# A change to a kernel

A Trainium2 kernel in Tile. Each change is traced through the code before it is run; then its result is given, and at the end why.

## The inputs

From the reference program:

~~~python
kernel_name = 'mk_conv_preact_d2_conv_nhwc96_8543c6'
~~~

The reference program's inputs, by name, type and shape:

~~~text
x: float32 [16, 64, 64, 96]
L0_conv_W1: float32 [384, 96]
L0_conv_b1: float32 [384]
L0_conv_W2: float32 [96, 384]
L0_conv_b2: float32 [96]
L0_conv_coef: float32 [384, 3]
L1_conv_in_proj_w: float32 [384, 96]
L1_conv_conv_w: float32 [192, 1, 3, 3]
L1_conv_conv_b: float32 [192]
L1_conv_x_proj_weight: float32 [4, 38, 192]
L1_conv_dt_projs_weight: float32 [4, 192, 6]
L1_conv_dt_projs_bias: float32 [4, 192]
L1_conv_A_logs: float32 [768, 16]
L1_conv_Ds: float32 [768]
L1_conv_out_norm_w: float32 [192]
L1_conv_out_norm_b: float32 [192]
L1_conv_out_proj_w: float32 [96, 192]
~~~

## The kernel

This version passes the check below. Parts that the changes do not touch are left out, as marked.

~~~python
from contextlib import ExitStack
import numpy as np
import concourse.bass as bass
import concourse.tile as tile
from concourse import mybir
from concourse._compat import with_exitstack
F32 = mybir.dt.float32
AF = mybir.ActivationFunctionType
ALU = mybir.AluOpType
AX = mybir.AxisListType
PSUM = bass.MemoryType.PSUM
C = 96
HW = 64
L = HW * HW
UPS = 100
PP = 25
PG = 5
HB = 3
DI = 2 * C
NS = 16
ND = 4
RANK = 6
T = 1024
NT = L // T
NQ = 4
QT = T // NQ
TB = 512
GEPS = 1e-5
NEPS = 1e-5
BOTH = "natural_log_exp_and_others"
WAIT = -1
VEC = -2
LIGHT = -3
FILL = -4
# ... lines 35 to 39 left out
):
    nc = tc.nc
    B = x.shape[0]
    const = ctx.enter_context(tc.tile_pool(name="const", bufs=1))
    dram = ctx.enter_context(tc.tile_pool(name="dram", bufs=2, space=bass.MemoryType.DRAM))
    dimg = ctx.enter_context(tc.tile_pool(name="dimg", bufs=3, space=bass.MemoryType.DRAM))
    def load(src, name):
        t = const.tile(list(src.shape), F32, name=name)
        nc.sync.dma_start(out=t, in_=src)
        return t
# ... lines 50 to 62 left out
    zwt_s = const.tile([C, DI], F32, name="zwt_s")
    nc.sync.dma_start(out=zwt_s, in_=inpt[:, DI:2 * DI])
    half_s = const.tile([128, 128], F32, name="half_s")
    nc.vector.tensor_scalar(half_s, ident_s, 0.5, None, ALU.mult)
    nc.vector.tensor_scalar(dtw_s, dtw_s, 0.5, None, ALU.mult)
    one_s = const.tile([128, 1], F32, name="one_s")
    nc.gpsimd.memset(one_s, 1.0)
    eps_g = const.tile([128, 1], F32, name="eps_g")
    nc.gpsimd.memset(eps_g, GEPS)
    eps_n = const.tile([128, 1], F32, name="eps_n")
    nc.gpsimd.memset(eps_n, NEPS)
    mean_s = const.tile([128, C], F32, name="mean_s")
    nc.gpsimd.memset(mean_s, 1.0 / DI)
    w2c_s = const.tile([128, HB, C], F32, name="w2c_s")
    mt_s = const.tile([C, C], F32, name="mt_s")
    cb_s = const.tile([C, 1], F32, name="cb_s")
    wtap_s = const.tile([C, 9, DI], F32, name="wtap_s")
    pd_s = const.tile([128, 2, DI], F32, name="pd_s")
    ow_s = const.tile([128, 2, C], F32, name="ow_s")
    ob_s = const.tile([128, 2, C], F32, name="ob_s")
    ro_s = const.tile([128, C], F32, name="ro_s")
    with tc.tile_pool(name="setup", bufs=1) as sp, tc.tile_pool(name="setup_ps", bufs=1, space=PSUM) as spp:
        w1_r = sp.tile([128, HB, C], F32, name="w1_r")
        nc.sync.dma_start(out=w1_r, in_=w1)
        w2_r = sp.tile([128, HB, C], F32, name="w2_r")
        nc.sync.dma_start(out=w2_r, in_=w2t)
        cf = sp.tile([128, HB, 3], F32, name="cf")
        nc.sync.dma_start(out=cf, in_=coef)
        b2_r = sp.tile([C, 1], F32, name="b2_r")
        nc.sync.dma_start(out=b2_r, in_=b2)
        w2c1 = sp.tile([128, HB, C], F32, name="w2c1")
        cv = sp.tile([128, HB], F32, name="cv")
# ... lines 95 to 100 left out
        m_ps = spp.tile([C, C], F32, name="m_ps")
# ... lines 102 to 104 left out
        cb_ps = spp.tile([C, 1], F32, name="cb_ps")
# ... lines 106 to 108 left out
        inx = sp.tile([C, DI], F32, name="inx")
        nc.sync.dma_start(out=inx, in_=inpt[:, 0:DI])
        cw = sp.tile([C, 9, DI], F32, name="cw")
        nc.sync.dma_start(out=cw, in_=convw.partition_broadcast(C))
# ... lines 113 to 116 left out
        dsk_r = sp.tile([128, 2, ND], F32, name="dsk_r")
        nc.sync.dma_start(out=dsk_r, in_=dsk)
        dsum = sp.tile([128, 2], F32, name="dsum")
        nc.vector.tensor_reduce(dsum, dsk_r, AX.X, ALU.add)
        nc.vector.memset(dsum[0:64, 1:2], 1.0)
        on_r = sp.tile([128, 2, 2], F32, name="on_r")
        nc.sync.dma_start(out=on_r[:, :, 0], in_=onw)
        nc.sync.dma_start(out=on_r[:, :, 1], in_=onb)
        op_r = sp.tile([128, 2, C], F32, name="op_r")
# ... lines 126 to 131 left out
        nc.vector.tensor_copy(ob_s[64:128, 1, 0:64], ident_s[64:128, 64:128])
        nc.vector.memset(ro_s, 0.0)
        nc.vector.tensor_copy(ro_s[0:C, :], ident_s[0:C, 0:C])
        nc.vector.tensor_copy(ro_s[C:128, 64:C], ident_s[C:128, C:128])
    b16 = ctx.enter_context(tc.tile_pool(name="b16", bufs=1))
    b18 = ctx.enter_context(tc.tile_pool(name="b18", bufs=1))
    b2p = ctx.enter_context(tc.tile_pool(name="b2", bufs=12))
    small = ctx.enter_context(tc.tile_pool(name="small", bufs=1))
    lin = const.tile([C, C], F32, name="lin")
    banks = []
    put_off, beating = [], []
    def later(*args, **kwargs):
        if beating:
            put_off.append((args, kwargs))
        else:
            nc.sync.dma_start(*args, **kwargs)
    def send(kept=0):
        while len(put_off) > kept:
            args, kwargs = put_off.pop(0)
            nc.sync.dma_start(*args, **kwargs)
    def bank(shape, name):
        return banks[-1].tile(shape, F32, name=name, tag="bank")
    def piece(shape, name):
        return b2p.tile(shape, F32, name=name, tag="piece")
    def parts(out, in_, n=4, start=nc.sync.dma_start):
        step = L // n
        for i in range(n):
            start(out=out[:, step * i:step * i + step], in_=in_[:, step * i:step * i + step])
    def norm(xt, s=None):
        if s is None:
            s = small.tile([C, 8], F32, name="gs")
            for t in range(8):
                junk = piece([C, TB], "junk")
                nc.scalar.activation(junk, xt[:, TB * t:TB * t + TB], AF.Identity, accum_out=s[:, t:t + 1])
                if t < 7:
                    yield LIGHT
        m_ps = bank([C, 8], "m_ps")
        nc.tensor.matmul(m_ps, lhsT=gmask_s, rhs=s, start=True, stop=True)
        yield
        junk8 = small.tile([C, 8], F32, name="junk8")
        nmean = small.tile([C, 1], F32, name="nmean")
        nc.scalar.activation(junk8, m_ps, AF.Identity, scale=-1.0, accum_out=nmean)
        s2 = small.tile([C, 8], F32, name="gs2")
        for t in range(8):
            junk = piece([C, TB], "junk")
            nc.scalar.activation(
                junk, xt[:, TB * t:TB * t + TB], AF.Square, bias=nmean, accum_out=s2[:, t:t + 1]
            )
            if t < 7:
                yield LIGHT
        v_ps = bank([C, 8], "v_ps")
        nc.tensor.matmul(v_ps, lhsT=gmask_s, rhs=s2, start=True, stop=True)
        yield
        var = small.tile([C, 1], F32, name="var")
        nc.scalar.activation(junk8, v_ps, AF.Identity, accum_out=var)
        rg = small.tile([C, 1], F32, name="rg")
        nc.scalar.activation(var, var, AF.Ln, bias=eps_g[0:C])
        nc.scalar.activation(rg, var, AF.Exp, scale=-0.5)
        nb = small.tile([C, 1], F32, name="nb")
        nc.scalar.activation(nb, nmean, AF.Identity, scale=rg)
        return rg, nb
    def front(mi):
        x_h = x[mi]
        made = image[mi] = {
            "xs": dimg.tile([3, 128, L], F32, name="xs_d"),
            "z": dimg.tile([DI, L], F32, name="z_d"),
            "x1": dimg.tile([C, L], F32, name="x1_d"),
        }
        xt = b16.tile([C, L], F32, name="xt", tag="b16")
        for i in range(4):
            cols = slice(L // 4 * i, L // 4 * (i + 1))
            nc.sync.dma_start(out=xt[:, cols], in_=xc[mi][:, cols])
            if i % 2:
                yield
        rg, nb = yield from norm(xt)
        lin_ps = bank([C, C], "lin_ps")
        nc.scalar.activation(lin_ps, mt_s, AF.Identity, scale=rg)
        k_ps = bank([C, 1], "k_ps")
        nc.tensor.matmul(k_ps, lhsT=mt_s, rhs=nb, start=True, stop=True)
        def fetch_x(cg):
            xr = []
            for i in range(2):
                t = piece([128, 8, HW], "xr")
                for a in range(2):
                    c0 = 48 * a + 16 * cg + 8 * i
                    nc.sync.dma_start(out=t[64 * a:64 * a + 64], in_=x_h[:, c0:c0 + 8, :])
                xr.append(t)
            return xr
        asked = [fetch_x(0), fetch_x(1)]
        yield VEC
        shift = small.tile([C, 1], F32, name="shift")
        nc.vector.tensor_add(shift, k_ps, cb_s)
        nc.vector.tensor_add(lin, lin_ps, ident_s[0:C, 0:C])
        s_d = dram.tile([UPS, HW, C], F32, name="s_d")
        def widen(t1, g):
            ps = bank([C, PG, UPS], "xu_ps")
            for p in range(PG):
                nc.tensor.matmul(
                    ps[:, p, :], lhsT=t1[:, PG * g + p, :], rhs=up_s[0:HW, :], start=True, stop=True
                )
            return ps
        def normed(ps):
            xu = piece([C, PG, UPS], "xu")
            nc.scalar.activation(xu, ps, AF.Identity, scale=rg, bias=nb)
            return xu
        t2 = []
        def narrow():
            d_ps = bank([128, PG * C], "d_ps")
            for a in range(2):
                nc.tensor.matmul(
                    d_ps[64 * a:64 * a + 64], lhsT=down_s, rhs=t2[a].rearrange("q p c -> q (p c)"),
                    start=True, stop=True, skip_group_check=True,
                )
            t2.clear()
            return d_ps
        def stow(sd, row):
            for a in range(2):
                later(
                    out=s_d[row + PG * a:row + PG * a + PG].rearrange("p j c -> j p c"),
                    in_=sd[64 * a:64 * a + 64].rearrange("j (p c) -> j p c", c=C),
                )
        def keep_o(o_ps):
            t2.append(piece([UPS, PG, C], "t2"))
            nc.scalar.copy(t2[-1], o_ps)
# ... lines 256 to 271 left out
        for p0 in range(0, UPS, PP):
            t1 = b18.tile([HW, PP, C], F32, name="t1", tag="b18")
# ... lines 274 to 291 left out
            for g in range(PP // PG):
# ... lines 293 to 295 left out
                def grow(j):
                    h_ps.append(bank([128, PG * UPS], "h_ps"))
                    nc.tensor.matmul(
                        h_ps[j], lhsT=w1t_s[:, 128 * j:128 * (j + 1)],
                        rhs=xu.rearrange("c p q -> c (p q)"), start=True, stop=True,
                    )
                def square(j):
                    hsq.append(piece([128, PG * UPS], "hsq"))
                    nc.scalar.activation(hsq[j], h_ps[j], AF.Square, bias=b1_s[:, j:j + 1])
# ... lines 305 to 311 left out
                if more:
                    xu_ps = widen(t1, g + 1)
                elif p0 + PP < UPS:
                    asked += [fetch_x(0), fetch_x(1)]
                yield
# ... lines 317 to 320 left out
                for p in range(PG):
                    for j in range(HB):
# ... lines 323 to 325 left out
                        )
                if len(t2) == 2:
                    rows.append(row - 2 * PG)
                    d_ps = narrow()
                yield
        empty(p0)
        rows.append(row - PG)
        d_ps = narrow()
        yield
        empty(p0)
        def fetch_s(first, n):
            t = b18.tile([UPS, n, C], F32, name="s", tag="b18")
            for k in range(0, n, 8):
                nc.sync.dma_start(out=t[:, k:k + 8, :], in_=s_d[:, first + k:first + k + 8, :])
            return t, first
        JS = 40
        yield
        send()
        s, s_first = fetch_s(0, JS)
        for _ in range(2):
            yield
        x1 = xt
        x1v = x1.rearrange("c (h w) -> c h w", w=HW)
        sums = small.tile([C, 8], F32, name="gs")
        done = {}
        def put(j0):
            nc.scalar.activation(
                x1v[:, :, j0:j0 + 8], done.pop(j0).rearrange("c w h -> c h w"), AF.Identity, bias=shift,
                accum_out=sums[:, j0 // 8:j0 // 8 + 1],
            )
        for j0 in range(0, HW, 8):
            if j0 - 16 in done:
                put(j0 - 16)
            if j0 == JS:
                s, s_first = fetch_s(JS, HW - JS)
                for _ in range(2):
                    yield
            done[j0] = bank([C, 8, HW], "e_ps")
            nc.tensor.matmul(
                done[j0].rearrange("c w h -> c h w"), lhsT=lin, rhs=x1v[:, :, j0:j0 + 8], start=True, stop=False,
                skip_group_check=True,
            )
            for j in range(8):
                nc.tensor.matmul(
                    done[j0][:, j, :], lhsT=s[:, j0 + j - s_first, :], rhs=down_s, start=False, stop=True,
                    skip_group_check=True,
                )
            yield LIGHT
        for j0 in sorted(done):
            put(j0)
        parts(made["x1"], x1, start=later)
        rg, nb = yield from norm(x1, sums)
        xgp = b18.tile([C, HW + 2, HW + 2], F32, name="xgp", tag="b18")
        for edge in (xgp[:, 0, :], xgp[:, HW + 1, :], xgp[:, 1:HW + 1, 0], xgp[:, 1:HW + 1, HW + 1]):
            nc.vector.memset(edge, 0.0)
        for t in range(8):
            nc.scalar.activation(
                xgp[:, 8 * t + 1:8 * t + 9, 1:HW + 1],
                x1[:, TB * t:TB * t + TB].rearrange("c (h w) -> c h w", w=HW), AF.Identity, scale=rg, bias=nb,
            )
            yield LIGHT
        for i, n, tiles, both in ((1, 64, 4, 4), (0, 128, 8, 0)):
            col = b16.tile([128, tiles * TB], F32, name="col", tag="b16")
            halves = [(n * k, t0) for k, t0 in enumerate((0, both)[:128 // n])]
            turned = None
            def turn(t, row, z):
                nc.scalar.copy(
                    col.rearrange("c (w h) -> c w h", w=HW)[:, :, 8 * t:8 * t + 8],
                    row.rearrange("c (h w) -> c w h", w=HW),
                )
                for p, t0 in halves:
                    cols = slice(TB * (t + t0), TB * (t + t0) + TB)
                    nc.sync.dma_start(out=made["xs"][2 * i, 0:n, cols], in_=row[p:p + n])
                    nc.sync.dma_start(out=made["z"][128 * i:128 * i + n, cols], in_=z[p:p + n])
            for t in range(tiles):
                c_ps = bank([128, 8, HW], "c_ps")
                if turned is not None:
                    turn(*turned)
                for tap in range(9):
                    dy, dx = divmod(tap, 3)
                    for p, t0 in halves:
                        h0 = 8 * (t + t0) + dy
                        nc.tensor.matmul(
                            c_ps[p:p + n], lhsT=wtap_s[:, tap, 128 * i:128 * i + n],
                            rhs=xgp[:, h0:h0 + 8, dx:dx + HW], start=(tap == 0), stop=(tap == 8),
                            skip_group_check=True,
                        )
                    if tap in (3, 7):
                        yield
                z_ps = bank([128, 8, HW], "z_ps")
                for p, t0 in halves:
                    h0 = 8 * (t + t0) + 1
                    nc.tensor.matmul(
                        z_ps[p:p + n], lhsT=zwt_s[:, 128 * i:128 * i + n], rhs=xgp[:, h0:h0 + 8, 1:HW + 1],
                        start=True, stop=True, skip_group_check=True,
                    )
                yield WAIT
                row, z = piece([128, TB], "row"), piece([128, TB], "z")
                nc.scalar.activation(row, c_ps.rearrange("c h w -> c (h w)"), AF.Silu, bias=convb_s[:, i:i + 1])
                nc.scalar.activation(z, z_ps.rearrange("c h w -> c (h w)"), AF.Silu)
                nc.scalar.preload_act_table_set(BOTH)
                turned = t, row, z
                yield
            turn(*turned)
            if i == 0:
                parts(made["xs"][1], col, start=later)
            else:
                for p, t0 in halves:
                    to = made["xs"][2, 64:128, :].rearrange("c (w h) -> c w h", h=HW)
                    for w0 in range(0, HW, 16):
                        later(
                            out=to[:, w0:w0 + 16, 8 * t0:8 * t0 + 32],
                            in_=col[p:p + n].rearrange("c (w h) -> c w h", w=HW)[:, w0:w0 + 16, :],
                        )
    def finish(mi):
        y_d, xs_d, z_d, x1_d = (image[mi][k] for k in ("y", "xs", "z", "x1"))
        ycol = [b18.tile([128, L], F32, name="ycol0", tag="b18"), b16.tile([64, L], F32, name="ycol1", tag="b16")]
        send()
        for i in range(3):
            for half in range(2):
                cols = slice(L // 4 * (2 * i + half), L // 4 * (2 * i + half + 1))
                if i < 2:
                    nc.sync.dma_start(out=ycol[0][:, cols], in_=y_d[1, 0:128, cols])
                else:
                    cols = slice(L // 2 * half, L // 2 * half + L // 2)
                    nc.sync.dma_start(out=ycol[1][:, cols], in_=y_d[1, 128:DI, cols])
            yield
        def fetch_y(t):
            cols = slice(TB * t, TB * t + TB)
            y0, u0, yu = piece([128, TB], "y0"), piece([128, TB], "u0"), piece([128, TB], "yu")
            nc.sync.dma_start(out=y0, in_=y_d[0, 0:128, cols])
            nc.sync.dma_start(out=u0, in_=xs_d[0, :, cols])
            nc.sync.dma_start(out=yu[0:64], in_=y_d[0, 128:DI, cols])
            nc.sync.dma_start(out=yu[64:128], in_=xs_d[2, 0:64, cols])
            return y0, u0, yu
        def centre(t, ob, n):
            oc = slice(128 * ob, 128 * ob + n)
            y_ps = bank([n, 8, HW], "yc")
            y0, u0, yu = into
            for i, (w, of) in enumerate(((pmat_s[:, 0, oc], y0), (pd_s[:, 0, oc], u0), (pd_s[:, 1, oc], yu))):
                nc.tensor.matmul(
                    y_ps, lhsT=w, rhs=of.rearrange("c (h w) -> c h w", w=HW), start=(i == 0), stop=False
                )
            for i in range(2):
                nc.tensor.matmul(
                    y_ps.rearrange("c h w -> c w h"), lhsT=pmat_s[0:128 if i == 0 else 64, i, oc],
                    rhs=ycol[i].rearrange("c (w h) -> c w h", h=HW)[:, :, 8 * t:8 * t + 8],
                    start=False, stop=(i == 1),
                )
            return y_ps.rearrange("c h w -> c (h w)")
        def squared(yc, n):
            sq = piece([128, TB], "sq")
            nc.scalar.activation(sq[0:n], yc, AF.Square)
            return sq
        def scaled(yc, z, n):
            yz = piece([n, TB], "yz")
            nc.vector.tensor_mul(yz, yc, z)
            return yz
        def rooted(o_ps, r, z0, zx, rx):
            nc.vector.tensor_mul(rx[0:C], o_ps, r)
            e_ps = bank([C, TB], "oe_ps")
            for i, (w, of) in enumerate(((ob_s[:, 0, :], z0), (ob_s[:, 1, :], zx), (ro_s, rx))):
                nc.tensor.matmul(e_ps, lhsT=w, rhs=of, start=(i == 0), stop=(i == 2))
            return e_ps
        def fetch_z(t):
            cols = slice(TB * t, TB * t + TB)
            z0, zx, rx = piece([128, TB], "z0"), piece([128, TB], "zx"), piece([128, TB], "rx")
            nc.sync.dma_start(out=z0, in_=z_d[0:128, cols])
            nc.sync.dma_start(out=zx[0:64], in_=z_d[128:DI, cols])
            nc.sync.dma_start(out=zx[64:128], in_=x1_d[0:64, cols])
            nc.sync.dma_start(out=rx[C:128], in_=x1_d[64:C, cols])
            return z0, zx, rx
        into, left, e_ps = fetch_y(0), None, None
        yield
        for t in range(9):
            if left is not None:
                yield FILL
                e_ps = rooted(*left)
                yield
            if t < 8:
                yc0 = centre(t, 0, 128)
                z0, zx, rx = fetch_z(t)
            yield
            if e_ps is not None:
                o = piece([C, TB], "o")
                nc.scalar.copy(o, e_ps)
                later(out=out[mi, :, TB * t - TB:TB * t], in_=o)
            if t == 8:
                break
            if t % 3 == 0:
                yield
            sq0 = squared(yc0, 128)
            yc1 = centre(t, 1, 64)
            yield FILL
            yz0 = scaled(yc0, z0, 128)
            yield
            sq1 = squared(yc1, 64)
            v_ps = bank([C, TB], "v_ps")
            nc.tensor.matmul(v_ps, lhsT=mean_s, rhs=sq0, start=True, stop=False)
            nc.tensor.matmul(v_ps, lhsT=mean_s[0:64], rhs=sq1[0:64], start=False, stop=True)
            if t < 7:
                into = fetch_y(t + 1)
            yield FILL
            yz1 = scaled(yc1, zx[0:64], 64)
            yield
            r = sq0[0:C]
            nc.scalar.activation(r, v_ps, AF.Ln, bias=eps_n[0:C])
            nc.scalar.activation(r, r, AF.Exp, scale=-0.5)
            o_ps = bank([C, TB], "o_ps")
            for i, (yz, n) in enumerate(((yz0, 128), (yz1, 64))):
                nc.tensor.matmul(o_ps, lhsT=ow_s[0:n, i, :], rhs=yz, start=(i == 0), stop=(i == 1))
            left = o_ps, r, z0, zx, rx
    blocks = [(0, 0, 0), (0, 2, 0), (2, 0, 0), (2, 2, 1), (1, 0, 1), (1, 2, 1)]
    once = [(0, lc) for lc in range(NT)] + [(1, lc) for lc in range(NT - 1, -1, -1)]
    steps = [(mi,) + st for mi in range(B) for st in once]
    image = {}
    def scan():
        with ExitStack() as es:
            pj = es.enter_context(tc.tile_pool(name="sc_pj", bufs=1))
            up_ = es.enter_context(tc.tile_pool(name="sc_u", bufs=4))
            prp = es.enter_context(tc.tile_pool(name="sc_pr", bufs=2))
            cp = es.enter_context(tc.tile_pool(name="sc_bc", bufs=5))
            p3 = es.enter_context(tc.tile_pool(name="sc_3", bufs=4))
            p4 = es.enter_context(tc.tile_pool(name="sc_4", bufs=4))
            po = es.enter_context(tc.tile_pool(name="sc_o", bufs=2))
            p2 = es.enter_context(tc.tile_pool(name="sc_2", bufs=2))
            yp = es.enter_context(tc.tile_pool(name="sc_y", bufs=1))
            stp = es.enter_context(tc.tile_pool(name="sc_st", bufs=2))
            dctx = es.enter_context(tc.tile_pool(name="dctx", bufs=3, space=bass.MemoryType.DRAM))
            tasks = [(v, t) for v in (0, 2, 1) for t in (0, TB)]
            def open_step(st):
                ctxs[st].update(
                    rows=dctx.tile([2, 2 * NS, T], F32, name="rows"),
                    delta=[dctx.tile([128, T], F32, name=f"delta_d{v}") for v in range(3)],
                    dtu=[dctx.tile([128, T], F32, name=f"dtu_d{v}") for v in range(3)],
                    pr={},
                )
            def fetch_u(st, v, t):
                mi, _, lc = steps[st]
                uv = up_.tile([128, TB], F32, name="u")
                nc.sync.dma_start(out=uv, in_=image[mi]["xs"][v, :, lc * T + t:lc * T + t + TB])
                return uv
            def mix(st, us, ps):
                pair = steps[st][1]
                pp = ps.tile([128, TB], F32, name="pp", tag="g")
                for v in range(3):
                    nc.tensor.matmul(pp, lhsT=xpt_s[:, pair, v, :], rhs=us[v], start=(v == 0), stop=(v == 2))
                return pp
            def mixed(st, t, pp):
                pr = prp.tile([128, TB], F32, name="pr")
                nc.scalar.activation(pr, pp, AF.Identity, bias=bumps_s)
                for r in range(2):
                    later(
                        out=ctxs[st]["rows"][r, :, t:t + TB], in_=pr[64 * r:64 * r + 2 * NS, :]
                    )
                ctxs[st]["pr"][t] = pr
            def task(st, k, ps, make):
                v, t = tasks[k]
                ctx, pair = ctxs[st], steps[st][1]
                u = fetch_u(st, v, t)
                s = ps.tile([128, TB], F32, name="s", tag="g")
                nc.tensor.matmul(
                    s, lhsT=dtw_s[:, pair, v, :], rhs=ctx["pr"][t], start=True, stop=False, skip_group_check=True
                )
                yield
                e, d, m, w = (make(k) for k in ("e", "d", "m", "w"))
                for _ in range(2):
                    yield
                nc.scalar.activation(m, s, AF.Abs, scale=2.0)
                nc.scalar.activation(e, m, AF.Exp, scale=-1.0)
                for _ in range(2):
                    yield
                nc.scalar.activation(w, e, AF.Identity, bias=one_s)
                nc.scalar.activation(d, e, AF.Ln, bias=one_s)
                for _ in range(3):
                    yield
                nc.scalar.activation(w, w, AF.Identity, scale=-1.0, bias=one_s)
                for by, of in ((half_s, m), (ident_s, w), (ident_s, e), (ident_s, d)):
                    nc.tensor.matmul(s, lhsT=by, rhs=of, start=False, stop=(of is d), skip_group_check=True)
                for _ in range(3):
                    yield
                dtu, delta = make("dtu"), make("delta")
                nc.vector.tensor_mul(dtu, s, u)
                nc.scalar.copy(delta, s)
                yield
                nc.sync.dma_start(out=ctx["dtu"][v][:, t:t + TB], in_=dtu)
                nc.sync.dma_start(out=ctx["delta"][v][:, t:t + TB], in_=delta)
            def near(name):
                return pj.tile([128, TB], F32, name=name)
            def all_work(mi_of):
                chain = [(st + (k > 5), k % 6) for st in range(len(steps)) for k in (3, 4, 5, 6, 7, 8)]
                current = task(*chain[0], gps, near)
                next(current)
                for b in range(len(chain)):
                    mine, bi = divmod(b, len(blocks))
                    more = mine + 1 < len(steps)
                    for p in range(3 * NQ):
                        if current is not None:
                            next(current, None)
                        if more and bi in (2, 3):
                            if p == 3:
                                if bi == 2:
                                    if steps[mine + 1][0] > mi_of():
                                        ahead_gen.drain()
                                        send()
                                    open_step(mine + 1)
                                us = [fetch_u(mine + 1, v, TB * (bi - 2)) for v in range(3)]
                            elif p == 10:
                                pp = mix(mine + 1, us, gps)
                            elif p == 11:
                                mixed(mine + 1, TB * (bi - 2), pp)
                        if p == 11:
                            current = None
                            if b + 1 < len(chain) and chain[b + 1][0] < len(steps):
                                current = task(*chain[b + 1], gps, near)
                                next(current)
                        yield
            def spread(out, what, ctx, bi, e):
                v, s0, r = blocks[bi]
                nc.sync.dma_start(
                    out=out,
                    in_=ctx[what][v][32 * (s0 + e):32 * (s0 + e) + 32, :].unsqueeze(1).to_broadcast([32, NQ, T]),
                )
            def fetch_dtu(ctx, bi):
                t = p2.tile([128, 2, T], F32, name="dtu")
                for e in range(2):
                    spread(t[:, e, :], "dtu", ctx, bi, e)
                return t
            def fetch_delta(ctx, bi, e):
                t = p3.tile([128, T], F32, name="delta")
                spread(t, "delta", ctx, bi, e)
                return t
            def fetch_bc(ctx, r, j, what):
                t = cp.tile([128, T], F32, name="bt" if what == 0 else "ct")
                first = NS * what + NQ * j
                nc.sync.dma_start(
                    out=t, in_=ctx["rows"][r, first:first + NQ, :].unsqueeze(0).to_broadcast([32, NQ, T])
                )
                return t
            ypart = {}
            def fetch_y0(lc, bi):
                y0 = yp.tile([128, 2 * QT], F32, name="y0")
                nc.sync.dma_start(out=y0, in_=ypart[lc, bi])
                return y0
            units = [(si_, bi, j) for si_ in range(len(steps)) for bi in range(len(blocks)) for j in range(NQ)]
            per_step = len(blocks) * NQ
            per_image = len(once) * per_step
            ctxs = [{} for _ in steps]
            bc, dtus, deltas = {}, {}, {}
            far_w = b18.tile([128, 6, TB], F32, name="far_w", tag="b18")
            far = {k: far_w[:, i, :] for i, k in enumerate(("e", "d", "m", "w", "dtu", "delta"))}
            def begin(t, ps):
                us = [fetch_u(0, v, t) for v in range(3)]
                yield
                pp = mix(0, us, ps)
                yield
                mixed(0, t, pp)
                yield
                yield from task(0, t // TB, ps, far.get if t else near)
                if t == 0:
                    yield from task(0, 2, ps, near)
            open_step(0)
            with tc.tile_pool(name="side_ps", bufs=4, space=PSUM) as side:
# ... lines 689 to 700 left out
            banks.append(es.enter_context(tc.tile_pool(name="b_ps", bufs=2, space=PSUM)))
            aps = es.enter_context(tc.tile_pool(name="sc_aps", bufs=1, space=PSUM))
            yps = es.enter_context(tc.tile_pool(name="sc_yps", bufs=1, space=PSUM))
            gps = es.enter_context(tc.tile_pool(name="sc_gps", bufs=1, space=PSUM))
            y0s, states, ys = {}, [None] * len(blocks), {}
            def group(n, e):
                st, bi, _ = units[n]
                v, s0, r = blocks[bi]
                return 2 * steps[st][1] + r, s0 + e if v < 2 else 4 + e
            das, bs, odds = {}, {}, {}
            def decay(n, e):
                k, g = group(n, e)
                da = aps.tile([128, T], F32, name="da", tag=f"da{e}")
                nc.scalar.activation(da, deltas[n // NQ, e], AF.Exp, scale=a_s[:, k, g, units[n][2]:units[n][2] + 1])
                das[n, e] = da
            def drive(n):
                b = p4.tile([128, 2, T], F32, name="b")
                bt = bc[0, blocks[units[n][1]][2], units[n][2]]
                nc.gpsimd.tensor_mul(b, dtus[n // NQ], bt.unsqueeze(1).to_broadcast([128, 2, T]))
                bs[n] = b
            def recur(n, e, out):
                st, bi, j = units[n]
                pair = steps[st][1]
                da, b = das.pop((n, e)), bs[n][:, e, :]
                before = 0.0 if st % NT == 0 else states[bi][0][:, e, j:j + 1]
                if pair == 0:
                    nc.vector.tensor_tensor_scan(out, da, b, before, ALU.mult, ALU.add)
                else:
                    nc.vector.tensor_tensor_scan(out[:, ::-1], da[:, ::-1], b[:, ::-1], before, ALU.mult, ALU.add)
            def keep(n, e, h, copy):
                st, bi, j = units[n]
                if st % NT < NT - 1:
                    end = h[:, T - 1:T] if steps[st][1] == 0 else h[:, 0:1]
                    copy(states[bi][1][:, e, j:j + 1], end)
            def read_out(n):
                st, bi, j = units[n]
                _, pair, lc = steps[st]
                if j == 0:
                    ys[n // NQ] = yps.tile([128, 2, QT], F32, name="y")
                y = ys[n // NQ]
                if j == 0 and pair == 1:
                    nc.tensor.matmul(
                        y.rearrange("p e t -> p (e t)"), lhsT=ident_s, rhs=y0s.pop((lc, bi)), start=True,
                        stop=False, skip_group_check=True,
                    )
                b = bs.pop(n)
                weighed = b[:, 0, :], odds.pop(n, b[:, 1, :])
                for e in range(2):
                    for q in range(NQ):
                        nc.tensor.matmul(
                            y[32 * q:32 * q + 32, e, :], lhsT=fold_s, rhs=weighed[e][:, QT * q:QT * q + QT],
                            start=(pair == 0 and j == 0 and e == 0), stop=(j == NQ - 1), skip_group_check=True,
                        )
            def store(n):
                st, bi, _ = units[n]
                mi, pair, lc = steps[st]
                v, s0, r = blocks[bi]
                yt = yp.tile([128, 2, QT], F32, name="yt")
                nc.scalar.copy(yt, ys.pop(n // NQ))
                yield
                if pair == 0:
                    part = dram.tile([128, 2 * QT], F32, name="part", tag=f"part{lc}_{bi}")
                    ypart[lc, bi] = part
                    nc.sync.dma_start(out=part, in_=yt.rearrange("p e t -> p (e t)"))
                else:
                    g = s0 if v < 2 else 4
                    for q in range(NQ):
                        first = T * lc + QT * q
                        nc.sync.dma_start(
                            out=image[mi]["y"][r, 32 * g:32 * g + 64, first:first + QT].rearrange(
                                "(e c) t -> c e t", e=2
                            ),
                            in_=yt[32 * q:32 * q + 32, :, :],
                        )
            class Background:
                def __init__(self, gen):
                    self.gen, self.said, self.n = gen, None, 0
                def step(self):
                    self.said = next(self.gen, 0)
                    self.n += 1
                    if self.said == 0:
                        self.gen = None
                def at(self, position):
                    if self.gen is None:
                        return
                    if position == 2:
                        if self.said == LIGHT:
                            self.step()
                        if self.gen is not None and self.said not in (VEC, FILL) and (self.said != WAIT or j == NQ - 2):
                            self.step()
                    elif self.said == (VEC, FILL)[position] or (self.said == LIGHT and position == 1 and j >= 2):
                        self.step()
                def drain(self):
                    while self.gen is not None:
                        self.step()
            ahead_gen = behind_gen = Background(None)
            work = None
            def slot(position):
                back = ahead_gen if ahead_gen.gen is not None else behind_gen
                last_place = j == NQ - 1 and position == 2
                if last_place:
                    back.at(position)
                next(work, None)
                if not last_place:
                    back.at(position)
                if back is ahead_gen and back.gen is None and position == 2:
                    behind_gen.at(position)
            last = len(units) - 1
            work = all_work(lambda: mi)
            for n in range(2):
                drive(n)
            for e in range(2):
                decay(0, e)
            storing = None
            beating.append(True)
            for n, (st, bi, j) in enumerate(units):
                mi, pair, lc = steps[st]
                v, s0, r = blocks[bi]
                m = n // NQ
                if n % per_image == 0:
                    image[mi]["y"] = dram.tile([2, DI, L], F32, name="y_d")
                    behind_gen.drain()
                    send()
                    ahead_gen = behind_gen = Background(None)
                    if mi + 1 < B:
                        ahead_gen = Background(front(mi + 1))
                elif n % per_image == 2 and mi > 0:
                    behind_gen = Background(finish(mi - 1))
                if j == 0:
                    new = stp.tile([128, 2, NQ], F32, name="new", tag=f"st{bi}")
                    states[bi] = (states[bi][1] if states[bi] else None, new)
                if j == 0:
                    ahead = None
                    if bi + 1 < len(blocks):
                        ahead = ctxs[st], bi + 1
                    elif n + NQ <= last:
                        ahead = ctxs[st + 1], 0
                    if ahead:
                        dtus[m + 1] = fetch_dtu(*ahead)
                elif j < 3 and ahead:
                    deltas[m + 1, 2 - j] = fetch_delta(*ahead, 2 - j)
                odd_here = j == NQ - 1
                h = das[n, 1] if odd_here else bs[n][:, 1, :]
                recur(n, 1, h)
                if not odd_here:
                    decay(n + 1, 1)
                slot(0)
                if storing is not None:
                    next(storing, 0)
                    storing = None
                if not odd_here:
                    odds[n] = po.tile([128, T], F32, name="odd")
# ... lines 853 to 895 left out
    with tc.manual_schedule():
        with tc.tile_pool(name="first_ps", bufs=8, space=PSUM) as pool:
# ... lines 898 to 902 left out
        with tc.tile_pool(name="last_ps", bufs=8, space=PSUM) as pool:
# ... lines 904 to 907 left out
def _rows(edge):
    p, j = np.arange(UPS)[:, None], np.arange(HW)[None, :]
    k = np.arange(1, HW // 2 + 1)
    weight = np.where(k == HW // 2, edge, 1.0)
    at = (p * HW - j * UPS) % (UPS * HW)
    return 1.0 + 2.0 * np.cos(2 * np.pi * ((at[:, :, None] * k) % (UPS * HW)) / (UPS * HW)) @ weight
# ... lines 914 to 920 left out
    made = {
        "up": np.concatenate([up.T, up.T]),
        "down": down,
        "fold": p128[:, None] // NQ == c32[None, :],
        "ident": np.eye(128),
        "gmask": (c[:, None] // 3 == c[None, :] // 3) / (3.0 * L),
# ... lines 927 to 930 left out
def _blocks(a):
    return np.stack([a[0:128], np.concatenate([a[128:], a[128:]])], axis=1)
# ... lines 933 to 942 left out
        at = slice(o + 2 * NS, o + 2 * NS + RANK + 1)
# ... lines 944 to 969 left out
def kernel(**inputs):
# ... lines 971 to 973 left out
    B = arrays["x"].shape[0]
    nc = bacc.Bacc("TRN2", target_bir_lowering=False, num_devices=1, dynamic_dma_scratch_size=1024)
    args = {
        k: nc.dram_tensor(f"in_{k}", a.shape, mybir.dt.from_np(a.dtype), kind="ExternalInput").ap()
        for k, a in arrays.items()
    }
    args["out"] = nc.dram_tensor("out_0", (B, C, L), F32, kind="ExternalOutput").ap()
# ... lines 981 to 986 left out
~~~

## The check

Each version is built for the chip and then run in the instruction-level simulator with its race detector on. The run must end, and the outputs must be finite and agree with the reference within bounds. A version can fail by a data race, a semaphore race, a deadlock, NaN or inf, wrong values, a read of memory that it has not written, or a refusal by the build. The simulator fills memory that was never written with NaN and refuses most reads of bytes that still belong to an earlier tile. Tile gives a tile its slot at its first write; tiles of one tag take their slots in the order in which the code first writes them, while other ready work may be reordered; a deadlock over slots is found when the kernel is built.

## Change 1, to the kernel above

~~~diff
--- before.py
+++ after.py
@@ -135,7 +135,8 @@
         nc.vector.tensor_copy(ro_s[C:128, 64:C], ident_s[C:128, C:128])
     b16 = ctx.enter_context(tc.tile_pool(name="b16", bufs=1))
     b18 = ctx.enter_context(tc.tile_pool(name="b18", bufs=1))
-    b2p = ctx.enter_context(tc.tile_pool(name="b2", bufs=12))
+    b16b = ctx.enter_context(tc.tile_pool(name="b16b", bufs=1))
+    b2p = ctx.enter_context(tc.tile_pool(name="b2", bufs=4))
     small = ctx.enter_context(tc.tile_pool(name="small", bufs=1))
     lin = const.tile([C, C], F32, name="lin")
     banks = []
@@ -151,8 +152,25 @@
             nc.sync.dma_start(*args, **kwargs)
     def bank(shape, name):
         return banks[-1].tile(shape, F32, name=name, tag="bank")
+    ring, turn_of = [], [0]
     def piece(shape, name):
-        return b2p.tile(shape, F32, name=name, tag="piece")
+        at = turn_of[0] % (4 + len(ring))
+        turn_of[0] += 1
+        if at < 4:
+            return b2p.tile(shape, F32, name=name, tag="piece")
+        t = ring[at - 4][0:shape[0], 0:int(np.prod(shape[1:]))]
+        if len(shape) == 2:
+            return t
+        return t.rearrange("p (a b) -> p a b", b=shape[2])
+    def widen_ring(pool, tag):
+        wide = pool.tile([128, 8, TB], F32, name="wide", tag=tag)
+        ring[:] = [wide[:, i, :] for i in range(8)]
+    ycol0 = {}
+    def fetch_ycol0(mi, k):
+        if mi not in ycol0:
+            ycol0[mi] = b16b.tile([128, L], F32, name="ycol0", tag="b16b")
+        cols = slice(TB * k, TB * k + TB)
+        nc.sync.dma_start(out=ycol0[mi][:, cols], in_=image[mi]["y"][1, 0:128, cols])
     def parts(out, in_, n=4, start=nc.sync.dma_start):
         step = L // n
         for i in range(n):
@@ -192,6 +210,7 @@
         return rg, nb
     def front(mi):
         x_h = x[mi]
+        widen_ring(b16b, "b16b")
         made = image[mi] = {
             "xs": dimg.tile([3, 128, L], F32, name="xs_d"),
             "z": dimg.tile([DI, L], F32, name="z_d"),
@@ -337,13 +356,14 @@
             t = b18.tile([UPS, n, C], F32, name="s", tag="b18")
             for k in range(0, n, 8):
                 nc.sync.dma_start(out=t[:, k:k + 8, :], in_=s_d[:, first + k:first + k + 8, :])
+                if k == 16 and k + 8 < n:
+                    yield
             return t, first
         JS = 40
         yield
         send()
-        s, s_first = fetch_s(0, JS)
-        for _ in range(2):
-            yield
+        s, s_first = yield from fetch_s(0, JS)
+        yield
         x1 = xt
         x1v = x1.rearrange("c (h w) -> c h w", w=HW)
         sums = small.tile([C, 8], F32, name="gs")
@@ -357,7 +377,7 @@
             if j0 - 16 in done:
                 put(j0 - 16)
             if j0 == JS:
-                s, s_first = fetch_s(JS, HW - JS)
+                s, s_first = yield from fetch_s(JS, HW - JS)
                 for _ in range(2):
                     yield
             done[j0] = bank([C, 8, HW], "e_ps")
@@ -371,9 +391,14 @@
                     skip_group_check=True,
                 )
             yield LIGHT
+        yield
         for j0 in sorted(done):
             put(j0)
-        parts(made["x1"], x1, start=later)
+        def hand_on(k):
+            cols = slice(L // 4 * k, L // 4 * (k + 1))
+            later(out=made["x1"][:, cols], in_=x1[:, cols])
+        hand_on(0)
+        hand_on(1)
         rg, nb = yield from norm(x1, sums)
         xgp = b18.tile([C, HW + 2, HW + 2], F32, name="xgp", tag="b18")
         for edge in (xgp[:, 0, :], xgp[:, HW + 1, :], xgp[:, 1:HW + 1, 0], xgp[:, 1:HW + 1, HW + 1]):
@@ -383,7 +408,10 @@
                 xgp[:, 8 * t + 1:8 * t + 9, 1:HW + 1],
                 x1[:, TB * t:TB * t + TB].rearrange("c (h w) -> c h w", w=HW), AF.Identity, scale=rg, bias=nb,
             )
+            if t in (0, 2):
+                hand_on(2 + t // 2)
             yield LIGHT
+        ring.clear()
         for i, n, tiles, both in ((1, 64, 4, 4), (0, 128, 8, 0)):
             col = b16.tile([128, tiles * TB], F32, name="col", tag="b16")
             halves = [(n * k, t0) for k, t0 in enumerate((0, both)[:128 // n])]
@@ -425,6 +453,8 @@
                 nc.scalar.activation(z, z_ps.rearrange("c h w -> c (h w)"), AF.Silu)
                 nc.scalar.preload_act_table_set(BOTH)
                 turned = t, row, z
+                if i == 0 and mi > 1:
+                    fetch_ycol0(mi - 2, t)
                 yield
             turn(*turned)
             if i == 0:
@@ -439,17 +469,17 @@
                         )
     def finish(mi):
         y_d, xs_d, z_d, x1_d = (image[mi][k] for k in ("y", "xs", "z", "x1"))
-        ycol = [b18.tile([128, L], F32, name="ycol0", tag="b18"), b16.tile([64, L], F32, name="ycol1", tag="b16")]
         send()
-        for i in range(3):
-            for half in range(2):
-                cols = slice(L // 4 * (2 * i + half), L // 4 * (2 * i + half + 1))
-                if i < 2:
-                    nc.sync.dma_start(out=ycol[0][:, cols], in_=y_d[1, 0:128, cols])
-                else:
-                    cols = slice(L // 2 * half, L // 2 * half + L // 2)
-                    nc.sync.dma_start(out=ycol[1][:, cols], in_=y_d[1, 128:DI, cols])
-            yield
+        widen_ring(b18, "b18")
+        if mi not in ycol0:
+            for k in range(8):
+                fetch_ycol0(mi, k)
+        ycol = [ycol0.pop(mi), b16.tile([64, L], F32, name="ycol1", tag="b16")]
+        for half in range(2):
+            cols = slice(L // 2 * half, L // 2 * half + L // 2)
+            nc.sync.dma_start(out=ycol[1][:, cols], in_=y_d[1, 128:DI, cols])
+            if half == 0:
+                yield
         def fetch_y(t):
             cols = slice(TB * t, TB * t + TB)
             y0, u0, yu = piece([128, TB], "y0"), piece([128, TB], "u0"), piece([128, TB], "yu")
@@ -512,7 +542,7 @@
                 later(out=out[mi, :, TB * t - TB:TB * t], in_=o)
             if t == 8:
                 break
-            if t % 3 == 0:
+            if t % 2 == 0:
                 yield
             sq0 = squared(yc0, 128)
             yc1 = centre(t, 1, 64)
@@ -579,7 +609,7 @@
                         out=ctxs[st]["rows"][r, :, t:t + TB], in_=pr[64 * r:64 * r + 2 * NS, :]
                     )
                 ctxs[st]["pr"][t] = pr
-            def task(st, k, ps, make):
+            def task(st, k, ps, make, late=False):
                 v, t = tasks[k]
                 ctx, pair = ctxs[st], steps[st][1]
                 u = fetch_u(st, v, t)
@@ -589,7 +619,7 @@
                 )
                 yield
                 e, d, m, w = (make(k) for k in ("e", "d", "m", "w"))
-                for _ in range(2):
+                for _ in range(0 if late else 2):
                     yield
                 nc.scalar.activation(m, s, AF.Abs, scale=2.0)
                 nc.scalar.activation(e, m, AF.Exp, scale=-1.0)
@@ -616,10 +646,16 @@
                 chain = [(st + (k > 5), k % 6) for st in range(len(steps)) for k in (3, 4, 5, 6, 7, 8)]
                 current = task(*chain[0], gps, near)
                 next(current)
+                pp = waiting = None
                 for b in range(len(chain)):
                     mine, bi = divmod(b, len(blocks))
                     more = mine + 1 < len(steps)
                     for p in range(3 * NQ):
+                        if pp is not None and p == 0:
+                            mixed(*pp)
+                            pp = None
+                        elif p == 1 and waiting is not None:
+                            current, waiting = waiting, None
                         if current is not None:
                             next(current, None)
                         if more and bi in (2, 3):
@@ -630,15 +666,16 @@
                                         send()
                                     open_step(mine + 1)
                                 us = [fetch_u(mine + 1, v, TB * (bi - 2)) for v in range(3)]
-                            elif p == 10:
-                                pp = mix(mine + 1, us, gps)
                             elif p == 11:
-                                mixed(mine + 1, TB * (bi - 2), pp)
+                                pp = mine + 1, TB * (bi - 2), mix(mine + 1, us, gps)
                         if p == 11:
                             current = None
                             if b + 1 < len(chain) and chain[b + 1][0] < len(steps):
-                                current = task(*chain[b + 1], gps, near)
-                                next(current)
+                                if pp is not None:
+                                    waiting = task(*chain[b + 1], gps, near, True)
+                                else:
+                                    current = task(*chain[b + 1], gps, near)
+                                    next(current)
                         yield
             def spread(out, what, ctx, bi, e):
                 v, s0, r = blocks[bi]
@@ -772,14 +809,16 @@
                             ),
                             in_=yt[32 * q:32 * q + 32, :, :],
                         )
+            DR=[]
             class Background:
                 def __init__(self, gen):
                     self.gen, self.said, self.n = gen, None, 0
                 def step(self):
                     self.said = next(self.gen, 0)
                     self.n += 1
+                    if DR: print("@drainstep", self.n, flush=True)
                     if self.said == 0:
-                        self.gen = None
+                        self.gen = None; print('@end', n % per_image, self.n, flush=True)
                 def at(self, position):
                     if self.gen is None:
                         return
@@ -819,7 +858,9 @@
                 m = n // NQ
                 if n % per_image == 0:
                     image[mi]["y"] = dram.tile([2, DI, L], F32, name="y_d")
+                    DR.append(1)
                     behind_gen.drain()
+                    DR.clear()
                     send()
                     ahead_gen = behind_gen = Background(None)
                     if mi + 1 < B:
~~~

### Trace

1. The hunks in order.
- New pool `b16b`; `b2p` drops from 12 to 4 slots.
- `piece` takes turns over 4 pool slots and 8 slices of one `wide` tile. `widen_ring` and `fetch_ycol0` (tag `b16b`) are new.
- `front` calls `widen_ring(b16b, "b16b")`.
- `fetch_s` becomes a generator; yields move.
- The `x1` store is split into `hand_on(0..3)`; `ring.clear()` comes before the convolution.
- `front(mi)` prefetches `ycol0[mi - 2]` when `i == 0`.
- `finish` calls `widen_ring(b18, "b18")`; `ycol[0]` comes from `b16b`; one more yield pattern (`t % 2`).
- `task` gains `late`; `mix` moves to p = 11, `mixed` to p = 0 of the next block; tag `g`.
- Prints and the list `DR`.

2. Space. `b2p` loses 8 × 2048 = 16384 bytes per partition, and `b16b` adds 8 × 512 × 4 = 16384, the same size as `ycol0`. The `wide` in `b18` is 16384 bytes, below `xgp` at 66 × 66 × 4 = 17424. The total is unchanged.

3. Shapes of ring pieces. `xr` takes 512 columns with b = 64, `xu` 500 with b = 100, `t2` 100 partitions and 480 columns with b = 96. Every slice starts at partition 0 and fits 512 fp32 columns.

4. What the ring changes. A pool tile keeps its slot until its last reader is done. A ring slice is part of one tile, so the call 12 turns later gets the same bytes, and dependencies follow trace order. If that later piece is written in the trace before the older one is read, the read gets the newer data. The result is finite and raises no race. The question is whether any ring piece lives 12 calls or more.

5. Call order in `finish`, per trip t: `z0, zx, rx` (`fetch_z`), `o` (t ≥ 1), `sq0`, `yz0`, `sq1`, `y0, u0, yu` (t < 7), `yz1`. That is 11 calls in a middle trip. `rooted(*left)` for trip t runs at the top of trip t + 1.
- `z0` at offset 0 is last read in `rooted`, after offset 10 and before offset 11: span 10.
- `zx` and `rx` have shorter spans.
- `sq0` at offset 4 is read as `r` in `rooted`: span 6.
- `y0` at offset 7 is read in `centre(t, 1, 64)` after `sq0` of the next trip at offset 15: span 8.
All are below 12, so these hold.

6. `o` has a deferred reader: `later(out=out[...], in_=o)` is traced only at a `send`. Its slice is next written 12 calls on, by `sq0` of the next trip (offset 3 + 12 = 15), about 8 yields later. The `send(kept)` calls in the beat sit in lines 853 to 895, which are left out. In the passing code, an unsent `o` already held one of the 12 slots until its `send`. After the scan, whether `beating` is cleared is also in left-out lines. This place stays open and gives no finding.

7. Pool pieces among ring pieces. In a cycle of 12 turns, 4 go to the pool, so pool piece k + 4 comes 12 calls after piece k. With spans under 12, at most 4 pool pieces are alive at once, and no slot wait closes a cycle in `finish`.

8. First part of `front`. `junk` is never read. `asked` holds 4 `xr` pieces, fetched before the last `hsq` and the `t2` of the last group are made. Their consumers are in lines 256 to 325, which are left out, so their span cannot be counted. The visible calls between fetch and use are few: one `hsq`, `t2` and `sd`, which together with the 4 `xr` and the two of `fetch_x(2)` stay near 10. No overwrite follows from the printed lines.

9. Convolution after `ring.clear()`. Now `at = turn_of % 4`, always a pool tile. `row, z` of trip t are made at the end of the trip and read in `turn(*turned)` at the top of trip t + 1 by `nc.scalar.copy` and direct `dma_start` calls. These are traced before `row, z` of t + 1 are written, so 2 to 4 pieces are alive and 4 slots suffice.

10. Slot `b16b`, order of owners: `wide` of front(k), then `ycol0[k - 2]`, read by finish(k - 2), then `wide` of front(k + 1).
- The last users of `wide` are the `junk` writes in the second `norm`, and `send()` before `fetch_s` flushed the `sd` stores. `ycol0` is first written after `ring.clear()`.
- front(mi + 1) runs during image mi and fetches `image[mi - 1]["y"]`, which the scan of image mi − 1 has fully traced. In the passing code finish(mi − 1) already read that tile during image mi.
- `behind_gen.drain()` ends finish(mi − 1) before front(mi + 2) is created.
- With no prefetch, `if mi not in ycol0` loads all 8 column blocks of 512, covering L = 4096.

11. Slot `b18` and overlap of generators. `slot` steps `behind_gen` only once `ahead_gen.gen is None`, so `finish` starts after `front` ends and the shared `ring` list has one user at a time. `xgp` was last read by the convolution matmuls, before `wide` takes the slot that `ycol0` held. The next `t1` follows the drain and `send()`. For the last images, finish(B − 1) replaces the ring with a new `wide` after the same drain or the closing code. `far_w` is released after `begin`.

12. `hand_on` against `col`. `col` shares tag `b16` with `x1`. `hand_on(3)` is queued at t = 2. Five more yields pass before the convolution, and the first write of `col` comes in `turn` at trip 1. For front(0) `later` issues at once. In the passing code the store was queued earlier, so the margin shrinks; it rests on the unseen `send`. The four quarters cover columns 0 to 4095.

13. Chain timing. `chain[b + 1]` for bi = 2 is (st + 1, 0) with t = 0, and for bi = 3 it is (st + 1, 1) with t = 512.
- At p = 11 the current task must be done with `s`. After the initial `next`, calls at p = 0 and 1 pass yields, p = 2 does Abs, p = 4 does Ln, p = 7 the matmuls, p = 10 `dtu` and `delta`, p = 11 the stores. `mix` follows the last read of `s`.
- At p = 0, `mixed` reads `pp` and sets `ctxs[st]["pr"][t]`. At p = 1 the late task starts, and its matmul finds `pr`.
- The late task has no initial yields: p = 2 Abs, p = 4 Ln, p = 7 matmuls, p = 10 `dtu`, p = 11 stores. It completes on time.
- Tag `g` passes `s`, `pp`, `s` in trace order.
- `us` takes 3 of the 4 `u` slots from p = 3 while the task holds one; `mix` frees them before the next `fetch_u`.
- `rows` is queued one slot later. Its readers fetch for the next step, nearly a block away.

14. Prints. `n` and `per_image` in `step` are bound in `scan` once the loop runs; `Background` is stepped only there in the printed code. They emit no instruction.

15. Weighing. No printed line yields a certain fault. The riskiest new access is the reuse of a ring slice while an older piece is still to be read. For `z0` it is closed by `e_ps = rooted(*left)` standing ahead of `fetch_z(t)`, span 10 against a ring of 12. The deferred store of `o` and the spans in the left-out part of `front` remain the possible sources of wrong values, with a slot deadlock behind them. The forecast is a pass.

Verdict before the run: it passes the check (chance of passing: 66 in 100).

### Result

The version deadlocked.

~~~text
DeadlockException: Deadlock detected!
Tile hsq_748 (needed by I-749, InstActivation from kernel.py::323) is waiting for a slot of tag 'piece' of pool 'b2' (bufs=4); all of that tag's slots are held by hsq_736, hsq_738, t2_574, t2_730.
If the tiles on a line above must be live at the same time, raise bufs= for their tag or give some of them another tag.
  line 1022, in kernel: with tile.TileContext(nc) as tc:
~~~

## Trying a fix

I-749 writes hsq_748, but the four `b2` slots hold `hsq_736`, `hsq_738`, `t2_574` and `t2_730`. Both `t2` tiles are released only by `narrow`, which runs once `len(t2) == 2` and after the group's products. The five groups of a `t1` block are an odd number, so one pair straddles two blocks. Its first tile likely also outlives the `xr` fetches, placing a full cycle before `narrow`. Twelve freely released slots allowed that; the change's strict rotation hands hsq_748 a pool turn while that reader lies behind it in manual order. A `t2` in a ring slice would instead be overwritten silently, so raising `bufs` is no cure. The pair needs storage outside the rotation. Two slices of `wide` supply it without more SBUF, indexed by `len(t2)` and reused only after `t2.clear()`.

~~~diff
--- before.py
+++ after.py
@@ -212,4 +212,5 @@
         x_h = x[mi]
         widen_ring(b16b, "b16b")
+        held = [ring.pop() for _ in range(2)]
         made = image[mi] = {
             "xs": dimg.tile([3, 128, L], F32, name="xs_d"),
@@ -271,5 +272,5 @@
                 )
         def keep_o(o_ps):
-            t2.append(piece([UPS, PG, C], "t2"))
+            t2.append(held[len(t2)][0:UPS, 0:PG * C].rearrange("p (a b) -> p a b", b=C))
             nc.scalar.copy(t2[-1], o_ps)
         u_ps, o_ps, d_ps, rows = None, None, None, []
~~~

The straddling pair no longer takes `b2` slots, and `narrow` is traced before either private slice is rewritten. Space is unchanged. Other pieces of `front` now rotate over 4 + 6 = 10 places, but two groups also make two fewer calls, so the deferred `sd` store keeps about its old margin. The prefetched `xr` pieces likely span at most nine calls. Left-out lines could still hide a longer span or a late send, hence a moderate chance. Chance of passing: 66 in 100.

The patched version deadlocked.

~~~text
DeadlockException: Deadlock detected!
Tile hsq_752 (needed by I-753, InstActivation from kernel.py::324) is waiting for a slot of tag 'piece' of pool 'b2' (bufs=4); all of that tag's slots are held by hsq_740, hsq_742, t2_576, t2_734.
If the tiles on a line above must be live at the same time, raise bufs= for their tag or give some of them another tag.
  line 1023, in kernel: with tile.TileContext(nc) as tc:
~~~

### A second try, on top of the first

The first try named the right mechanism but fell short in coverage. The message still shows `t2_576` and `t2_734` in tag `piece` of `b2`, although the patched `keep_o` requests no piece, so a left-out line likely makes the straddling pair by its own `piece` call named "t2". I-753 writes hsq_752; `hsq_740` and `hsq_742` hold the other two slots. Six instructions or tiles after `t2_734` comes `hsq_740`, and `narrow`, the reader of both `t2` tiles, is again traced behind the blocked write. The repair must act where every request passes: inside `piece`. It hands each "t2" one of two slices of `wide` in alternation, without advancing the rotation. A third follows only after `narrow` has read and cleared the pair. `keep_o` returns to `piece`, so that one alternation serves all of them.

~~~diff
--- before.py
+++ after.py
@@ -153,11 +153,16 @@
     def bank(shape, name):
         return banks[-1].tile(shape, F32, name=name, tag="bank")
-    ring, turn_of = [], [0]
+    ring, turn_of, held = [], [0], []
     def piece(shape, name):
-        at = turn_of[0] % (4 + len(ring))
-        turn_of[0] += 1
-        if at < 4:
-            return b2p.tile(shape, F32, name=name, tag="piece")
-        t = ring[at - 4][0:shape[0], 0:int(np.prod(shape[1:]))]
+        if name == "t2":
+            held.append(held.pop(0))
+            whole = held[-1]
+        else:
+            at = turn_of[0] % (4 + len(ring))
+            turn_of[0] += 1
+            if at < 4:
+                return b2p.tile(shape, F32, name=name, tag="piece")
+            whole = ring[at - 4]
+        t = whole[0:shape[0], 0:int(np.prod(shape[1:]))]
         if len(shape) == 2:
             return t
@@ -212,5 +217,5 @@
         x_h = x[mi]
         widen_ring(b16b, "b16b")
-        held = [ring.pop() for _ in range(2)]
+        held[:] = [ring.pop() for _ in range(2)]
         made = image[mi] = {
             "xs": dimg.tile([3, 128, L], F32, name="xs_d"),
@@ -272,5 +277,5 @@
                 )
         def keep_o(o_ps):
-            t2.append(held[len(t2)][0:UPS, 0:PG * C].rearrange("p (a b) -> p a b", b=C))
+            t2.append(piece([UPS, PG, C], "t2"))
             nc.scalar.copy(t2[-1], o_ps)
         u_ps, o_ps, d_ps, rows = None, None, None, []
~~~

Every piece named "t2" now leaves the `b2` rotation, wherever it is requested, so neither named holder can block a square. Twenty groups per image keep the alternation even, and space is unchanged. The other pieces of `front` rotate over ten places; an `xr` or a deferred `sd` living ten calls could help to fill the four slots and deadlock, or be overwritten in a ring slice. The visible order suggests fewer, but the left-out lines and later images remain unproven. Chance of passing: 62 in 100.

The patched version passed the check.

The pass confirms that keeping both `t2` out of the `b2` rotation cures the deadlock; the patched version was not run on a chip. The second run refuted the first forecast's "no longer takes `b2` slots": patching `keep_o` alone was a guess at left-out lines. The first try's "so raising `bufs` is no cure" was not tested: no version with more slots was run, and the message itself offers that remedy. That the two `t2` tiles are a pair straddling two blocks is likewise inferred, since the calls that make them are in left-out lines. The later hunks were not tested singly. Given up: until `ring.clear()`, `front` rotates its other pieces over ten places, not twelve. Deferred `sd` and `o` stores still rest on unseen sends.

## Why change 1 failed

The rule is in the message: tiles of one tag that are live together need as many slots. The change leaves `bufs=4`, and `if at < 4` sends four turns of every cycle to the pool, whatever the piece's lifetime. In a manual order, a write that waits for a slot cannot be passed by the later reader that would free it when that reader stands behind it on the same engine or, as here, behind the group's products, which read what it writes.

In the original kernel, `bufs=12` let a long-lived `t2` hold one slot among twelve while the other pieces went through the rest.

On a chip. The build stops while the instructions are being ordered, so no program exists and nothing reaches a chip.

The trace in hindsight. Step 8 stopped short: "The visible calls between fetch and use are few … stay near 10. No overwrite follows from the printed lines." It measured only the life of `xr` and asked only about overwrites. It listed `t2` as a call, never as a piece with its own span.

Step 7's slot argument needs "spans under 12" and was applied to `finish` alone. Step 4 had already narrowed the question to "whether any ring piece lives 12 calls or more", which leaves out the pieces on pool turns. Step 15 named a slot deadlock as a remaining possibility, yet the verdict was a pass without a count of the pool pieces alive in the first part of `front`.

Step 12 also miscounts, without bearing on the deadlock: after `hand_on(3)` at t = 2, the `yield LIGHT` of t = 2 to 7 gives six yields before the convolution, not five.

The risk was visible in `if len(t2) == 2` and the odd count 25 / 5 = 5, although which turns the pieces land on depends on left-out lines.

The other suspicion, the deferred store of `o`, is untouched in the patched version, where `o` still takes its place by turn. The simulator raised nothing there.

To carry over. When a change shrinks `bufs` or hands out pieces by turn number, measure the longest-lived piece in every phase, including one that waits for a partner across an outer loop boundary with an odd group count. Then count the tiles of the tag that are live at that point against the slots.
